# A change to a kernel

A Trainium2 kernel in Tile. Each change is traced through the code before it is run; then its result is given, and at the end why.

## The inputs

From the reference program:

~~~python
kernel_name = 'mk_prb_d2_jaxref_r8_e03c52'
~~~

The reference program's inputs, by name, type and shape:

~~~text
L0_attn_x: float32 [8, 512, 128]
L0_attn_W_q: float32 [128, 128]
L0_attn_W_dkv: float32 [128, 32]
L0_attn_W_uk: float32 [32, 128]
L0_attn_W_uv: float32 [32, 128]
L0_attn_W_o: float32 [128, 128]
L0_attn_ln_gamma: float32 [32]
L0_attn_ln_beta: float32 [32]
L0_ffn_Wg: float32 [128, 8]
L0_ffn_bg: float32 [8]
L0_ffn_W1: float32 [8, 128, 512]
L0_ffn_b1: float32 [8, 512]
L0_ffn_W2: float32 [8, 512, 128]
L0_ffn_b2: float32 [8, 128]
L1_attn_cons_vec: float32 [16]
L1_attn_Wq: float32 [128, 128]
L1_attn_bq: float32 [128]
L1_attn_Wk: float32 [128, 128]
L1_attn_bk: float32 [128]
L1_attn_Wv: float32 [128, 128]
L1_attn_bv: float32 [128]
L1_attn_cg_W: float32 [128, 16]
L1_attn_cg_b: float32 [16]
L1_attn_am_W: float32 [16, 16]
L1_attn_am_b: float32 [16]
L1_attn_ca_Win: float32 [128, 384]
L1_attn_ca_bin: float32 [384]
L1_attn_ca_Wout: float32 [128, 128]
L1_attn_ca_bout: float32 [128]
L1_attn_mc_Win: float32 [128, 384]
L1_attn_mc_bin: float32 [384]
L1_attn_mc_Wout: float32 [128, 128]
L1_attn_mc_bout: float32 [128]
L1_attn_Wo: float32 [128, 128]
L1_attn_bo: float32 [128]
L1_ffn_w1_w: float32 [512, 128]
L1_ffn_w1_s: float32 [512]
L1_ffn_w2_w: float32 [512, 128]
L1_ffn_w2_s: float32 [512]
L1_ffn_h1_w: float32 [512, 512]
L1_ffn_h1_s: float32 [512]
L1_ffn_h2_w: float32 [512, 512]
L1_ffn_h2_s: float32 [512]
L1_ffn_w3_w: float32 [128, 512]
L1_ffn_w3_s: float32 [128]
~~~

## The kernel

This version passes the check below. Parts that the changes do not touch are left out, as marked.

~~~python
import heapq
import math
from contextlib import ExitStack
import concourse.bass as bass
import concourse.tile as tile
from concourse import mybir
from concourse.bass import ts
from concourse.masks import make_identity
from concourse._compat import with_exitstack
F32 = mybir.dt.float32
FR = mybir.dt.float32r
BF16 = mybir.dt.bfloat16
# ... lines 13 to 16 left out
AX = mybir.AxisListType
PSUM = bass.MemoryType.PSUM
DRAM = bass.MemoryType.DRAM
P = 128
D = 128
NB = 8
T = 512
NT = NB * T
CB = T // P
E = 8
# ... lines 27 to 29 left out
NEG = -1e30
# ... lines 31 to 33 left out
BLK = 256
NBLK = 2 * NT // BLK + E
NSL = NBLK * BLK // P
NCH = NT // P
NW = 2 * HID + 2 * NH * D
R8, R32 = 24, 96
# ... lines 40 to 45 left out
L1B = {"cao": (0, 128), "mcq": (128, 128), "mck": (256, 128), "mcv": (384, 128), "mco": (512, 128), "wo": (640, 128)}
L1B_N = 768
COLS = {
    "gamma": (0, 1), "beta": (1, 1), "bq": (2, 1), "bk": (3, 1), "cgb": (4, 1), "amb": (5, 1),
    "caq": (6, 1), "cak": (7, 1), "mcq": (8, 1), "mck": (9, 1), "bv": (10, 1), "cav": (11, 1), "mcv": (12, 1),
    "cao": (13, 1), "mco": (14, 1), "bo": (15, 1), "w3s": (16, 1),
    "w1s": (17, 4), "w2s": (21, 4), "h1s": (25, 4), "h2s": (29, 4), "b2": (33, 8), "b1": (41, 32),
}
# ... lines 54 to 60 stand in the diff
MOE, MOE_END = 0.0, S0 * 8 - 110
SM = (MOE_END - MOE) / NBLK
L1 = S0 * 8 + 4
FFN, S1F = L1 + 1.0, 123.0
MEND = S0 * 7 + 10
def part(t, where, name, i=None, n=None):
    at, size = where[name]
    if i is not None:
        at, size = at + i * n, n
    return t[..., at : at + size]
def f(ap):
    return ap.bitcast(F32)
class Kernel:
    def __init__(self, ctx, tc, a):
        self.ctx, self.tc, self.nc, self.a = ctx, tc, tc.nc, a
# ... lines 76 to 86 left out
    def pool(self, stack, name, bufs, space=None, side="left"):
        if space is None:
            return stack.enter_context(self.tc.tile_pool(name=name, bufs=bufs, side=side, reuse_waits="tile"))
        return stack.enter_context(self.tc.tile_pool(name=name, bufs=bufs, space=space))
    def name(self, s):
        self.n += 1
        return f"{s}_{self.n}"
    def ps(self, tag="p"):
        return self.pp.tile([P, T], F32, tag=tag, name=self.name(tag))
    def tmp(self, tag, bufs, shape=(P, T), dt=F32):
        return self.wk.tile(list(shape), dt, tag=tag, name=self.name(tag), bufs=bufs)
# ... lines 98 to 102 left out
    def split_psum(self, hi, lo, x, bias=None):
        nc = self.nc
        if bias is None:
            nc.scalar.copy(hi, x)
            nc.vector.tensor_tensor(lo, x, f(hi), ALU.subtract)
        else:
            nc.scalar.activation(hi, x, AF.Identity, bias=bias)
            nc.vector.scalar_tensor_tensor(lo, x, bias, f(hi), ALU.add, ALU.subtract)
# ... lines 111 to 121 left out
    def statistics(self, xs, bufs=2):
# ... lines 123 to 150 left out
    def normalise(self, xn, x, mv, r):
        for j in range(CB):
            self.nc.vector.tensor_scalar(
                xn[:, j, :], x[:, j, :], mv[:, j, 0:1], r[:, j : j + 1], ALU.subtract, ALU.mult
            )
    def flipped(self, ctx):
        t = self.ps()
        for c in range(CB):
            self.nc.tensor.transpose(t[:, ts(c, P)], ctx[:, c, :], self.ident)
        return t
    def scatter(self, hl, d, key):
        at = 0 if key else P
        self.nc.sync.dma_start(out=d[at : at + 2 * P].rearrange("(a p) n -> p a n", p=P), in_=f(hl))
        at = 2 * P if key else 0
        self.nc.sync.dma_start(out=d[at : at + P], in_=f(hl[:, 0, :]))
    def gather8(self, u, dq, dk):
        qk = self.tmp("qk", QK, (P, 2, 2, T), FR)
        q, k = dq.rearrange("(r h) n -> r h n", h=16), dk.rearrange("(r h) n -> r h n", h=16)
        for i in range(4):
            h = slice(8 * u + 2 * i, 8 * u + 2 * i + 2)
            self.nc.sync.dma_start(out=f(qk[32 * i : 32 * i + R8, 0]), in_=q[:, h])
            self.nc.sync.dma_start(out=f(qk[32 * i : 32 * i + R8 + 2, 1]), in_=k[:, h])
        return qk
    def gather32(self, u, dq, dk):
        qk = self.tmp("qk", QK, (P, 2, 2, T), FR)
        q, k = dq.rearrange("(r h) n -> r h n", h=4), dk.rearrange("(r h) n -> r h n", h=4)
        self.nc.sync.dma_start(out=f(qk[:R32, 0]), in_=q[:, 2 * u : 2 * u + 2])
        self.nc.sync.dma_start(out=f(qk[: R32 + 2, 1]), in_=k[:, 2 * u : 2 * u + 2])
# ... lines 179 to 194 stand in the diff
        jobs = []
        if causal:
            full = [[(3, g, 0)] for g in range(2)] + [[(2, g, 0), (0, g, 384)] for g in range(2)]
            full += [[(1, 0, 0), (1, 1, 256)]]
        else:
            full = [[(c, g, 0)] for c in range(CB) for g in range(2)]
        for blocks in full:
            jobs += [(i, blocks) for i in range(4)]
        for n, (i, blocks) in enumerate(jobs):
            yield t0 + (t1 - t0) * n / len(jobs)
            rows = slice(32 * i, 32 * i + R8)
            s = self.ps1.tile([P, T], F32, tag="s1", name=self.name("s1"))
            for c, g, at in blocks:
                nk = (c + 1) * P if causal else T
                nc.tensor.matmul(
                    s[:, at : at + nk], lhsT=qk[rows, 0, g, ts(c, P)], rhs=qk[rows, 1, g, :nk], start=True, stop=True
                )
            for c, g, at in blocks:
                most = mx[:, c, 4 * g + i : 4 * g + i + 1]
                if causal:
                    nk = (c + 1) * P
                    nc.vector.tensor_tensor_reduce(
                        self.masked[:, :nk], s[:, at : at + nk], self.mask[:, T - nk :], 1.0, 2 * NEG,
                        ALU.add, ALU.max, most,
# ... lines 219 to 240 stand in the diff
        if causal:
            jobs = [[(0, g, 0)] for g in range(2)] + [[(1, g, 0), (3, g, 384)] for g in range(2)]
            jobs += [[(2, 0, 0), (2, 1, 256)]]
        else:
            jobs = [[(c, g, 0)] for c in range(CB) for g in range(2)]
        first, last = jobs[0][0], jobs[-1][-1]
        step = (t1 - t0) / len(jobs)
        def weigh(blocks, pt):
            assert self.owner[0] == owner
            for c, g, at in blocks:
                q0 = c * P if causal else 0
                for i in range(4):
                    nc.tensor.matmul(
                        pv[32 * i : 32 * i + 32, q0:], lhsT=v[:, c, 4 * u + i, 23 * g : 23 * g + 32],
                        rhs=pt[:, i, at : at + T - q0], start=(c, g, at) == first, stop=(c, g, at) == last,
                    )
        before = None
        for n, blocks in enumerate(jobs):
            pt = None
            for i in range(4):
                yield t0 + step * (n + i / 4)
                if pt is None:
                    pt = self.tmp("pt", 2, (P, 4, T))
                rows = slice(32 * i, 32 * i + R8 + 2)
                s = self.ps2.tile([P, T], F32, tag="s2", name=self.name("s2"))
                for c, g, at in blocks:
                    q0 = c * P if causal else 0
                    nc.tensor.matmul(
                        s[:, at : at + T - q0], lhsT=qk[rows, 1, g, ts(c, P)], rhs=qk[rows, 0, g, q0:],
                        start=True, stop=True,
                    )
                nc.scalar.activation(pt[:, i, :], s, AF.Exp, scale=scale)
                if i == 2 and before is not None:
                    weigh(*before)
            if causal:
                for c, g, at in blocks:
                    d = pt[:, :, at : at + P]
                    nc.gpsimd.affine_select(
                        out=d, in_=d, compare_op=ALU.is_ge, fill=0.0, base=0,
                        pattern=[[0, 4], [1, P]], channel_multiplier=-1,
                    )
            before = (blocks, pt)
# ... lines 283 to 318 stand in the diff
        yield t
        t = self.ps()
# ... lines 321 to 345 stand in the diff
        tv = tv.rearrange("p c (i g d) -> p c i g d", g=2, d=8)
        for g in range(2):
            self.nc.scalar.copy(v[:, c0 : c0 + n, :, 32 * g : 32 * g + 8], tv[:, :, :, g, :])
    def build(self):
        nc, a = self.nc, self.a
        const = self.pool(self.ctx, "const", 1)
        self.wk = self.pool(self.ctx, "wk", 2)
        self.ps1 = self.pool(self.ctx, "ps1", 2, PSUM)
        self.ps2 = self.pool(self.ctx, "ps2", 2, PSUM)
        self.pp = self.pool(self.ctx, "pp", 1, PSUM)
        self.ppv = self.pool(self.ctx, "ppv", 1, PSUM)
# ... lines 357 to 369 stand in the diff
        nc.scalar.dma_start(out=self.cols, in_=a["cols"])
        self.bg = const.tile([P, E], F32, name="bg")
        nc.scalar.dma_start(out=self.bg, in_=a["bg"].to_broadcast([P, E]))
        self.before = const.tile([P, E, E], F32, name="before")
        nc.gpsimd.memset(self.before, 1.0)
        nc.gpsimd.affine_select(
            out=self.before, in_=self.before, compare_op=ALU.is_gt, fill=0.0, base=0,
            pattern=[[1, E], [-1, E]], channel_multiplier=0,
        )
        self.dq = [dram.tile([R8 * 16, T], F32, name=f"dq{i}") for i in range(2)]
        self.dk = [dram.tile([(R8 + 2) * 16, T], F32, name=f"dk{i}") for i in range(2)]
        self.dq32 = [dram.tile([R32 * 4, T], F32, name=f"dq32{i}") for i in range(2)]
        self.dk32 = [dram.tile([(R32 + 2) * 4, T], F32, name=f"dk32{i}") for i in range(2)]
        self.xn = dram.tile([NT, D], F32, name="xn")
        self.wd = dram.tile([E * P, NW + NH + 1], F32, name="wd")
# ... lines 385 to 390 stand in the diff
            [self.weights()]
            + [self.l0_route(b) for b in range(NB)]
            + [self.l0_plan(), self.l0_experts()]
            + [s for b in range(NB) for s in self.l0_streams(b)]
            + [s for b in range(NB) for s in self.l1_streams(b)]
        )
    def weights(self):
        with ExitStack() as left, ExitStack() as right:
            yield -3000
            self.l1p = self.pool(left, "w1p", 1)
            self.lp = self.pool(right, "w0", 1, side="right")
            self.mp = self.pool(right, "moe", 2, side="right")
            self.wdg = self.lp.tile([P, 40], F32, name="wdg")
            self.nc.sync.dma_start(out=self.wdg, in_=self.a["wdg"])
            self.lat = self.lp.tile([P, NCH, LAT], F32, name="lat")
            self.best = self.lp.tile([P, NCH, E], F32, name="best")
            self.which = self.lp.tile([P, NCH, E], U32, name="which")
            yield ROUTE - 4
            self.l0_pools()
            yield ROUTE - 2
            self.constants()
            self.gates = self.l1p.tile([P, NCH, 2], F32, name="gates")
            self.slots = self.l1p.tile([P, NCH, 2], U32, name="slots")
            yield from self.l0_experts_pools()
            yield -30
            self.weight(self.wo0, self.a["wo0"])
            yield L1 - 130
            self.l1_pools()
            yield MEND
            right.close()
            yield from self.l1_ffn_pools(right)
# ... lines 422 to 427 stand in the diff
        nc.gpsimd.memset(self.v8[:, :, :, 40:41], 1.0)
        minus = self.tmp("t", 2)
        nc.vector.memset(minus[:32], -1.0)
        for i in range(2):
            nc.sync.dma_start(out=self.dk[i][R8 * 16 :], in_=minus[:32])
            nc.sync.dma_start(out=self.dk32[i][R32 * 4 :], in_=minus[:8])
    def l0_pools(self):
        nc, a = self.nc, self.a
        self.w0 = self.lp.tile([P, 2, L0W_N], FR, name="w0")
        self.weight(self.w0, a["l0w"])
        self.k0 = self.lp.tile([P, L0K_N], FR, name="k0")
# ... lines 439 to 442 left out
        nc.vector.tensor_tensor(self.k0[64:96], t[64:96, :L0K_N], f(self.k0[64:96]), ALU.subtract)
        self.rope = self.lp.tile([P, 2, T], F32, name="rope")
        nc.scalar.dma_start(out=self.rope, in_=a["rope"].rearrange("s p t -> p s t"))
    def l0_experts_pools(self):
        nc, a = self.nc, self.a
        for e in range(E):
            yield WEIGHTS + 5 * e
            we = self.mp.tile([P, NW + NH + 1], F32, tag="we", name=self.name("we"), bufs=3)
# ... lines 451 to 456 left out
            nc.gpsimd.tensor_copy(we[:, NW + NH :], self.col("b2", e))
            yield WEIGHTS + 5 * e + 8
            for n in range(2):
                nc.scalar.copy(wv[:, n, 0].bitcast(FR), wv[:, n, 1])
                nc.gpsimd.tensor_tensor(wv[:, n, 1].bitcast(FR), wv[:, n, 1], wv[:, n, 0], ALU.subtract)
            nc.gpsimd.dma_start(out=self.wd[e * P : (e + 1) * P], in_=we)
    def l0_streams(self, b):
        return [self.l0_prepare(b)] + [self.l0_unit(b, u) for u in range(2)] + [
            self.l0_softmax(b, u) for u in range(2)] + [self.l0_sum(b)]
    def l0_route(self, b):
        nc = self.nc
        t0 = ROUTE + SR * b
        cs = ts(b, CB)
        yield t0 - 2000
        x = self.mp.tile([P, CB, D], F32, tag="xin", name=self.name("xin"), bufs=7)
        nc.sync.dma_start(out=x, in_=self.a["x"].rearrange("(c p) d -> p c d", p=P)[:, cs, :])
        self.done["xin", b] = x
        yield ROUTE - 10 + b
        if b % 2 == 0:
            self.done["stats", b] = mv, r, _ = *self.statistics([x, self.done["xin", b + 1]], NB // 2), 0
            self.done["stats", b + 1] = mv, r, CB
        yield t0
        mv, r, i = self.done.pop(("stats", b))
        xn = self.mp.tile([P, CB, D], F32, tag="hi", name=self.name("xrow"), bufs=3)
        self.normalise(xn, x, mv[:, i : i + CB], r[:, i : i + CB])
        nc.sync.dma_start(out=self.xn[b * T : (b + 1) * T].rearrange("(c p) d -> p c d", p=P), in_=xn)
        t = self.ps2.tile([P, T], F32, tag="s2", name=self.name("s2"))
        for j in range(CB):
            nc.tensor.transpose(t[:, ts(j, P)], xn[:, j, :], self.ident)
        xt = self.mp.tile([P, T], F32, tag="xs", name=self.name("xt"), bufs=3)
        nc.scalar.copy(xt, t)
        if b == 0:
            self.done["x0", b] = xt
        yield t0 + SR
        t = self.ps("fy"[b % 2])
        tv = t[:, : CB * 40].rearrange("p (c n) -> p c n", n=40)
        for j in range(CB):
            nc.tensor.matmul(tv[:, j, :], lhsT=xt[:, ts(j, P)], rhs=self.wdg, start=True, stop=True)
        yield t0 + 2 * SR
        nc.vector.tensor_copy(self.lat[:, cs], tv[:, :, :LAT])
        lg = self.mp.tile([P, CB, E], F32, tag="lg", name=self.name("lg"))
        nc.vector.tensor_tensor(lg, tv[:, :, LAT:], self.bg.unsqueeze(1).to_broadcast([P, CB, E]), ALU.add)
# ... lines 499 to 502 left out
    def l0_plan(self):
        nc = self.nc
        vec, pool = nc.vector, nc.gpsimd
        def new(name, shape, dt=F32):
            return self.lp.tile([P] + list(shape), dt, name=name)
        def rising(name, n, step, base=0, per_row=0):
            t = new(name, (n,))
            pool.iota(
                t, pattern=[[step, n]], base=base, channel_multiplier=per_row, allow_small_or_imprecise_dtypes=True
            )
            return t
        yield ROUTE + 30
        rows, cols = rising("rows", P, 1), rising("cols80", NSL, P)
        blocks, fill = rising("blocks", NBLK, 1), rising("fill", NT // BLK, BLK)
        token = rising("token", NCH, P, -NT // 2, 1)
        own = rising("own", 1, 0, -P, 1)
        ones = new("ones", (P,), BF16)
        pool.memset(ones, 1.0)
        earlier = new("earlier", (P,), BF16)
        pool.affine_select(
            out=earlier, in_=ones, compare_op=ALU.is_gt, fill=0.0, base=0, pattern=[[1, P]], channel_multiplier=-1
        )
        sel = new("sel", (NCH + 1, E), BF16)
        pool.memset(sel[:, NCH:], 0.0)
# ... lines 527 to 534 stand in the diff
                blocks[:, :E].unsqueeze(1).to_broadcast([P, NCH, E]), ALU.is_equal,
            )
        vec.tensor_tensor(sel[:, :NCH], mark[:, 0], mark[:, 1], ALU.add)
        t = self.ps("f")
        pos = t[:, : (NCH + 1) * E].rearrange("p (c e) -> p c e", e=E)
        nc.tensor.matmul(
            t[:, : (NCH + 1) * E], lhsT=earlier, rhs=sel.rearrange("p c e -> p (c e)"), start=True, stop=False
        )
        for c in range(NCH):
            nc.tensor.matmul(
                pos[:, c + 1 :, :], lhsT=ones, rhs=sel[:, c : c + 1, :].to_broadcast([P, NCH - c, E]),
                start=False, stop=c == NCH - 1,
            )
        slot = new("slot", (NCH + 1, E))
        vec.tensor_copy(slot, pos)
        used = new("used", (E, NT // BLK))
        vec.tensor_tensor(
            used, slot[:, NCH, :].unsqueeze(2).to_broadcast([P, E, NT // BLK]),
            fill.unsqueeze(1).to_broadcast([P, E, NT // BLK]), ALU.is_gt,
        )
        size = new("size", (E,))
        vec.tensor_reduce(size, used, AX.X, ALU.add)
        below = new("below", (E, E))
        vec.tensor_tensor(below, self.before, size.unsqueeze(1).to_broadcast([P, E, E]), ALU.mult)
        first = new("first", (E,))
        vec.tensor_reduce(first, below, AX.X, ALU.add)
        slot = slot[:, :NCH]
# ... lines 562 to 565 left out
        slots = new("slots", (NCH, 2))
# ... lines 567 to 569 left out
        slots = slots.rearrange("p c k -> p (c k)")
# ... lines 571 to 615 left out
        total = new("total", (NCH,))
# ... lines 617 to 619 left out
    def l0_experts(self):
# ... lines 621 to 625 left out
            we = self.mp.tile([P, NW + NH + 1], FR, tag="we", name=self.name("we"), bufs=3)
            self.gathered(f(we), self.wd, self.experts[:, j : j + 1])
            xg = self.mp.tile([P, 2, D], F32, tag="xg", name=self.name("xg"))
# ... lines 629 to 645 left out
        step = SM / 2
        for n in range(2 * NBLK + LAG):
# ... lines 648 to 675 left out
            yield t0 + step * 0.5
            j, q = divmod(n - LAG, 2)
            we = fetched[j][0]
            if q == 0:
                y = self.ps("y")
            hi, lo = hs.pop(n - LAG)
            for i in range(2):
                at = 2 * HID + (2 * q + i) * D
                self.product(
                    y[:, :BLK], (we[:, at : at + D], we[:, at + HID : at + HID + D]),
                    (hi[:, ts(i, BLK)], lo[:, ts(i, BLK)]), start=q == 0 and i == 0, stop=q == 1 and i == 1,
# ... lines 687 to 689 left out
            yb = self.mp.tile([P, BLK], F32, tag="yb", name=self.name("yb"))
            nc.scalar.activation(yb, y[:, :BLK], AF.Identity, bias=f(we[:, NW + NH : NW + NH + 1]))
            yield t0 + step * 0.9
            t = self.ps()
            for i in range(2):
                nc.tensor.transpose(t[:, ts(i, P)], yb[:, ts(i, P)], self.ident)
            yt = self.mp.tile([P, 2, D], F32, tag="yt", name=self.name("yt"))
            nc.vector.tensor_copy(yt.rearrange("p a d -> p (a d)"), t[:, :BLK])
            nc.sync.dma_start(
                out=self.ys[j * BLK : (j + 1) * BLK].rearrange("(a p) d -> p a d", p=P), in_=yt
            )
            fetched.pop(j)
            turned.pop(j)
    def gathered(self, out, rows, index):
# ... lines 704 to 710 stand in the diff
            xt = self.tmp("xh", 2, dt=FR), self.tmp("xl", 2, dt=FR)
            self.split(*xt, x)
        else:
            yield t0 - 14
            x = self.tmp("xr", 2, (P, CB, D))
            nc.sync.dma_start(out=x, in_=self.xn[b * T : (b + 1) * T].rearrange("(c p) d -> p c d", p=P))
            yield t0 - 2
            xt = self.turned_rows(x)
            yield t0
# ... lines 720 to 729 stand in the diff
        yield tu
        qk = self.done.pop(("qk0", b, u))
        pv = yield from self.softmax8(qk, self.v8, (0, b), u, True, 1.0 / math.sqrt(8), tu, tu + U0)
# ... lines 733 to 739 stand in the diff
        t = self.flipped(ctx)
        hl = self.pair()
        self.split_psum(hl[:, 0, :], hl[:, 1, :], t)
        yield tu + U0 + 12
        t = self.ps()
        self.product(t, (self.wo0[:, 0], self.wo0[:, 1]), (hl[:, 0, :], hl[:, 1, :]))
        att = self.tmp("att", 1)
        nc.scalar.copy(att, t)
        self.done["att", b] = att
    def l0_sum(self, b):
        nc = self.nc
        t0 = S0 * b + S0
        yield t0 + 14
        x = self.tmp("xr", 2, (P, CB, D))
        nc.sync.dma_start(out=x, in_=self.a["x"].rearrange("(c p) d -> p c d", p=P)[:, ts(b, CB), :])
        yield t0 + 17
        att = self.done.pop(("att", b))
        t = self.ps()
        for j in range(CB):
            nc.tensor.transpose(t[:, ts(j, P)], att[:, ts(j, P)], self.ident)
        nc.vector.tensor_tensor(x, t.rearrange("p (c d) -> p c d", d=D), x, ALU.add)
        nc.sync.dma_start(out=self.x1[b].rearrange("(c p) d -> p c d", p=P), in_=x)
    def l0_latents(self, b, xt, t0):
        nc = self.nc
        lat = self.lat[:, ts(b, CB)]
        mv, r = self.statistics([lat])
        lc = self.tmp("lc", 1, (P, CB, LAT))
        nc.vector.tensor_tensor(lc, lat, mv[:, :, 0:1].to_broadcast([P, CB, LAT]), ALU.subtract)
        ln = self.tmp("ln", 1, (P, CB, 3, LAT))
        nc.vector.tensor_tensor(
            ln, lc.unsqueeze(2).to_broadcast([P, CB, 3, LAT]),
            r.unsqueeze(2).unsqueeze(3).to_broadcast([P, CB, 3, LAT]), ALU.mult,
        )
        yield t0 + 4
        p = self.ps()
# ... lines 775 to 778 left out
        p = self.ps()
# ... lines 780 to 783 left out
        t = self.ps()
        for j in range(CB):
            nc.tensor.transpose(t[:96, ts(j, P)], ln[:, j].rearrange("p a l -> p (a l)"), self.ident)
        full = self.tmp("t", 2)
        nc.scalar.activation(
            full[:96], t[:96], AF.Identity,
            bias=part(self.cols, COLS, "beta")[:96], scale=part(self.cols, COLS, "gamma")[:96],
        )
        lst = self.lp.tile([P, T], FR, tag="lst", name=self.name("lst"))
        nc.vector.tensor_copy(lst[:96], full[:96])
        nc.vector.tensor_tensor(lst[32:64], full[32:64], f(lst[32:64]), ALU.subtract)
        yield t0 + 12
        p = self.ps()
        nc.tensor.matmul(p, lhsT=part(self.k0, L0K, "wuk")[:96], rhs=lst[:96], start=True, stop=True)
        c = self.turned(p, 0)
        yield t0 + 13
        p = self.ps()
        nc.tensor.matmul(p, lhsT=part(self.k0, L0K, "wuks")[:96], rhs=lst[:96], start=True, stop=True)
        self.rotated(c, p, self.dk[b % 2], True)
        yield S0 * b + 5
        t = self.ps()
        for j in range(CB):
            nc.tensor.matmul(
                t[:, ts(j, P)], lhsT=lst[:96, ts(j, P)], rhs=part(self.k0, L0K, "wuv")[:96], start=True, stop=True
            )
        self.values8(self.v8, t, 0, CB, 0, D)
        self.owner[0] = 0, b
    def turned(self, p, j):
        c = self.tmp(("tc", "ts")[j], 1)
        self.nc.vector.tensor_tensor(c, p, self.rope[:, j, :], ALU.mult)
        return c
    def rotated(self, c, p, d, key):
        r = self.turned(p, 1)
        self.nc.gpsimd.tensor_tensor(c, c, r, ALU.add)
        hl = self.pair()
        self.split(hl[:, 0, :], hl[:, 1, :], c)
        self.scatter(hl, d, key)
    def l1_pools(self):
        nc, a = self.nc, self.a
        wp = self.l1p
        self.la = wp.tile([P, 2, L1A_N], FR, name="l1a")
# ... lines 825 to 832 stand in the diff
        nc.vector.scalar_tensor_tensor(
            self.bias[:, 0:1], part(self.cols, COLS, "cao"), CAUSAL_W, t[:, 0:1], ALU.mult, ALU.add
        )
        nc.vector.tensor_scalar(self.bias[:, 1:2], part(self.cols, COLS, "mco"), META_W, None, ALU.mult)
        am = wp.tile([16, P + 1], F32, name="am")
        nc.sync.dma_start(out=am, in_=a["am"])
        p = self.ps()
        nc.tensor.matmul(p[:, 0:1], lhsT=am[:, :P], rhs=am[:, P : P + 1], start=True, stop=True)
        nc.vector.tensor_tensor(t[:, 1:2], p[:, 0:1], part(self.cols, COLS, "amb"), ALU.add)
        nc.vector.tensor_tensor(t[:, 1:2], t[:, 1:2], part(self.cols, COLS, "cgb"), ALU.add)
        nc.vector.tensor_scalar(self.bias[:, 2:3], t[:, 1:2], 0.5, None, ALU.mult)
    def l1_ffn_pools(self, st):
        nc, a = self.nc, self.a
        fp = self.pool(st, "ffn", 2, side="right")
        self.fp = fp
        def stage():
            return fp.tile([P, 2 * T], F32, tag="fh", name=self.name("stage"), bufs=5)
        self.f12 = fp.tile([P, 2, 2 * HID], FR, name="f12", bufs=1)
        self.weight(self.f12, a["f12"], stage())
        self.fh = []
        for n in ("h1", "h2"):
            w = fp.tile([P, 2, NH, HID], FR, name=n, tag=n, bufs=1)
# ... lines 855 to 859 left out
                )
            self.fh.append(w)
        self.f3 = fp.tile([P, 2, NH * D], FR, name="f3", bufs=1)
        self.weight(self.f3, a["w3"].rearrange("(c p) d -> p c d", p=P), stage())
# ... lines 864 to 871 stand in the diff
    def l1w(self, name, hl):
        return part(self.la, L1A, name)[:, hl] if name in L1A else part(self.lb, L1B, name)[:, hl]
    def col(self, name, i=0):
        return part(self.cols, COLS, name, i, 1)
    def projected(self, name, x):
        p = self.ps()
        self.product(p, (self.l1w(name, 0), self.l1w(name, 1)), x)
        return p
    def biased_rows(self, name, x, d, key):
        p = self.projected(name, x)
        hl = self.pair()
        self.split_psum(hl[:, 0, :], hl[:, 1, :], p, self.col(name))
        self.scatter(hl, d, key)
# ... lines 885 to 888 left out
    def l1_prepare(self, b):
        nc = self.nc
        t0 = L1 + S1 * b
# ... lines 892 to 894 left out
        yg = self.tmp("hl", 3, (P, 2 * CB, D))
# ... lines 896 to 904 left out
        xn = yield from self.normalised(x, t0 - 82)
        xt = self.turned_rows(xn)
        self.done["x1", b] = xt
# ... lines 908 to 910 left out
        nc.scalar.activation(mod, p, AF.Tanh, bias=self.bias[:, 2:3], scale=0.5)
        nc.vector.tensor_scalar(mod, mod, 1.0, None, ALU.add)
        yield t0 - 64
        p = self.projected("wq", xt)
        nc.vector.scalar_tensor_tensor(mod, p, self.col("bq"), mod, ALU.add, ALU.mult)
        hl = self.pair()
        self.split(hl[:, 0, :], hl[:, 1, :], mod)
        self.scatter(hl, self.dq[b % 2], False)
        yield t0 - 62
        p = self.projected("wk", xt)
        hl = self.pair()
        self.split_psum(hl[:, 0, :], hl[:, 1, :], p, self.col("bk"))
        self.scatter(hl, self.dk[b % 2], True)
        for c in range(0, CB, 2):
            yield t0 + 1.5 + c
            p = self.ps()
            for j in range(2):
                self.product(
                    p[:, ts(j, 2 * D)], (xt[0][:, ts(c + j, P)], xt[1][:, ts(c + j, P)]),
                    (self.l1w("v", 0), self.l1w("v", 1)),
                )
            self.values8(self.v8, p, c, 2, 0, 2 * D)
# ... lines 933 to 939 stand in the diff
        self.biased_rows("caq", xt, self.dq32[0], False)
        yield t0 + 38
# ... lines 942 to 951 stand in the diff
        yield tu
        qk = self.done.pop(("qk1", b, u))
        pv = yield from self.softmax8(qk, self.v8, (1, b), u, False, 0.5 / math.sqrt(8), tu, tu + 33)
# ... lines 955 to 961 stand in the diff
        p = self.flipped(ctx)
# ... lines 963 to 998 stand in the diff
            kept = self.fp.tile([P, T], F32, tag="kept", name=self.name("kept"), bufs=1)
            nc.vector.scalar_tensor_tensor(kept, p, CAUSAL_W, self.done.pop(("mixed", b)), ALU.mult, ALU.add)
            s = self.fp.tile([P, 2, T], FR, tag="summed", name=self.name("summed"), bufs=1)
            self.split(s[:, 0, :], s[:, 1, :], kept)
            nc.gpsimd.tensor_scalar(kept, kept, 1.0 - META_W, self.bias[:, 1:2], ALU.mult, ALU.add)
            self.done["summed", b] = s
            self.done["kept", b] = kept
            return
        kept = self.done.pop(("kept", b))
        nc.vector.scalar_tensor_tensor(kept, p, META_W, kept, ALU.mult, ALU.add)
        hl = self.pair()
        self.split(hl[:, 0, :], hl[:, 1, :], kept)
        yield tu + 22
        p = self.projected("wo", (hl[:, 0, :], hl[:, 1, :]))
        acc = self.tmp("acc", 2)
        nc.scalar.activation(acc, p, AF.Identity, bias=self.col("bo"))
        self.done["acc1", b] = acc
    def meta_prepare(self, b):
        nc = self.nc
        t1 = L1 + S1 * (b + 1)
        yield t1 + 9
        s = self.done["summed", b]
        sx = (s[:, 0, :], s[:, 1, :])
        self.biased_rows("mcq", sx, self.dq32[1], False)
        yield t1 + 11
        self.biased_rows("mck", sx, self.dk32[1], True)
        yield t1 + 13
        p = self.ps()
        for j in range(CB):
            self.product(
# ... lines 1029 to 1035 stand in the diff
        acc = self.done.pop(("acc1", b))
        nc.gpsimd.tensor_tensor(acc, acc, self.done.pop(("ffn", b)), ALU.add)
        x = self.tmp("xr", 2, (P, CB, D))
        nc.sync.dma_start(out=x, in_=self.x1[b].rearrange("(c p) d -> p c d", p=P))
        yield L1 + S1 * b + 117 + S1
        t = self.ps()
        for j in range(CB):
            nc.tensor.transpose(t[:, ts(j, P)], acc[:, ts(j, P)], self.ident)
        nc.vector.tensor_tensor(x, t.rearrange("p (c d) -> p c d", d=D), x, ALU.add)
        nc.sync.dma_start(out=self.a["out"].rearrange("(c p) d -> p c d", p=P)[:, ts(b, CB), :], in_=x)
    def l1_ffn(self, b):
        nc = self.nc
        t0 = FFN + S1F * b
        step = S1F / 12
        def halves():
            return self.fp.tile([P, 2, T], FR, tag="fh", name=self.name("fh"), bufs=5)
        yield t0
        xt = self.done.pop(("x1", b))
        h = []
        for c in range(NH):
            w = self.f12
            yield t0 + step * c / 2
            p = self.ps("f")
            self.product(p, (w[:, 0, ts(c, P)], w[:, 1, ts(c, P)]), xt)
            u = self.tmp("t", 2)
            nc.scalar.activation(u, p, AF.Tanh, scale=self.half[:, 0, c : c + 1])
            nc.vector.scalar_tensor_tensor(u, u, 1.0, p, ALU.add, ALU.mult)
# ... lines 1063 to 1066 left out
            hl = halves()
            self.split(hl[:, 0, :], hl[:, 1, :], u)
            h.append(hl)
        for n, s in enumerate(("h1s", "h2s")):
# ... lines 1071 to 1083 left out
            for c in range(NH):
                hl = halves()
# ... lines 1086 to 1095 left out
        nc.scalar.activation(acc, p, AF.Identity, scale=self.col("w3s"))
# ... lines 1097 to 1120 left out
        at, size = where[name]
# ... lines 1122 to 1191 left out
~~~

## The check

Each version is built for the chip and then run in the instruction-level simulator with its race detector on. The run must end, and the outputs must be finite and agree with the reference within bounds. A version can fail by a data race, a semaphore race, a deadlock, NaN or inf, wrong values, a read of memory that it has not written, or a refusal by the build. The simulator fills memory that was never written with NaN and refuses most reads of bytes that still belong to an earlier tile. Tile gives a tile its slot at its first write; tiles of one tag take their slots in the order in which the code first writes them, while other ready work may be reordered; a deadlock over slots is found when the kernel is built.

## Change 1, to the kernel above

~~~diff
--- before.py
+++ after.py
@@ -54,7 +54,7 @@
 COLS_N = 73
 S0, S1 = 60.0, 110.0
 U0 = S0 / 2
-QK = 4
+QK = 5
 LAG = 2
 ROUTE, SR = -100.0, 3.5
 WEIGHTS = -80.0
@@ -179,16 +179,19 @@
         return qk
     def shift_rows(self, mx, m, t1):
         nc = self.nc
-        mh = self.tmp("mh", 2, (P, CB, 2, m), FR)
-        nc.vector.tensor_copy(mh[:, :, 0, :], mx)
-        nc.vector.tensor_tensor(mh[:, :, 1, :], mx, f(mh[:, :, 0, :]), ALU.subtract)
+        mh = self.tmp("mh", 2, (P, CB, 2, m))
+        nc.vector.tensor_copy(mh[:, :, 0, :].bitcast(FR), mx)
+        nc.vector.tensor_tensor(mh[:, :, 1, :], mx, mh[:, :, 0, :], ALU.subtract)
         yield t1 + 2
+        n = CB * 2 * m
         t = self.ps()
-        for c in range(CB):
-            nc.tensor.transpose(t[: 2 * m, ts(c, P)], f(mh[:, c].rearrange("p a m -> p (a m)")), self.ident)
-        sh = self.tmp("sh", 1, (16, T), FR)
-        nc.scalar.copy(sh[: 2 * m], t[: 2 * m])
-        return sh
+        nc.tensor.transpose(t[:n, :P], mh.rearrange("p c a m -> p (c a m)"), self.ident)
+        sh = self.tmp("sh", 2, (64, P))
+        nc.scalar.copy(sh[:n], t[:n, :P])
+        d = self.ds[self.n_ds % len(self.ds)][:n]
+        self.n_ds += 1
+        nc.sync.dma_start(out=d, in_=sh[:n])
+        return d
     def shifts8(self, qk, causal, t0, t1):
         nc = self.nc
         mx = self.tmp("mx", 2, (P, CB, 8))
@@ -219,22 +222,28 @@
                     )
                 else:
                     nc.vector.tensor_reduce(most, s, AX.X, ALU.max)
-        sh = yield from self.shift_rows(mx, 8, t1)
-        for j in range(2):
+        d = yield from self.shift_rows(mx, 8, t1)
+        d = d.rearrange("(c a g i) q -> a i g c q", a=2, g=2, i=4)
+        for a in range(2):
             for g in range(2):
-                nc.sync.dma_start(out=f(qk[R8 + j :: 32, 0, g, :]), in_=f(sh[8 * j + 4 * g : 8 * j + 4 * g + 4]))
-    def shifts32(self, qk, t0, t1):
-        nc = self.nc
-        mx = self.tmp("mx", 2, (P, CB, 2))
-        for n in range(8):
-            yield t0 + (t1 - t0) * n / 8
-            c, g = n // 2, n % 2
+                nc.sync.dma_start(out=f(qk[R8 + a :: 32, 0, g, :]).rearrange("i (c q) -> i c q", c=CB), in_=d[a, :, g])
+    def shifts32(self, qks, t0, t1):
+        nc = self.nc
+        mx = self.tmp("mx", 2, (P, CB, 4))
+        for n in range(16):
+            yield t0 + (t1 - t0) * n / 16
+            c, h = n // 4, n % 4
             s = self.ps1.tile([P, T], F32, tag="s1", name=self.name("s1"))
-            nc.tensor.matmul(s, lhsT=qk[:R32, 0, g, ts(c, P)], rhs=qk[:R32, 1, g, :], start=True, stop=True)
-            nc.vector.tensor_reduce(mx[:, c, g : g + 1], s, AX.X, ALU.max)
-        sh = yield from self.shift_rows(mx, 2, t1)
-        for g in range(2):
-            nc.sync.dma_start(out=f(qk[R32 : R32 + 2, 0, g, :]), in_=f(sh[g : g + 3 : 2]))
+            qk = qks[h // 2]
+            nc.tensor.matmul(s, lhsT=qk[:R32, 0, h % 2, ts(c, P)], rhs=qk[:R32, 1, h % 2, :], start=True, stop=True)
+            nc.vector.tensor_reduce(mx[:, c, h : h + 1], s, AX.X, ALU.max)
+        d = yield from self.shift_rows(mx, 4, t1)
+        d = d.rearrange("(c a u g) q -> u g a c q", a=2, u=2, g=2)
+        for u in range(2):
+            for g in range(2):
+                nc.sync.dma_start(
+                    out=f(qks[u][R32 : R32 + 2, 0, g, :]).rearrange("a (c q) -> a c q", c=CB), in_=d[u, g]
+                )
     def softmax8(self, qk, v, owner, u, causal, scale, t0, t1):
         nc = self.nc
         pv = self.ppv.tile([P, T], F32, tag="pv", name=self.name("pv"))
@@ -283,36 +292,48 @@
         yield t1 + step / 2
         weigh(*before)
         return pv
-    def softmax32(self, qk, v, owner, u, scale, t0, t1):
+    def softmax32(self, qks, v, owner, scale, t0, t1):
         nc = self.nc
         pv = self.ppv.tile([P, T], F32, tag="pv", name=self.name("pv"))
-        step = (t1 - t0) / 8
-        def weigh(c, pt):
+        step = (t1 - t0) / 16
+        total = self.fp.tile([P, 4, T], F32, tag="total", name=self.name("total"), bufs=1)
+        def weigh(c, pt, before):
             assert self.owner[owner[0]] == owner[1:]
-            for g in range(2):
+            for h in range(4):
                 nc.tensor.matmul(
-                    pv[64 * g : 64 * g + 64, :], lhsT=v[:, c, 2 * u + g, :], rhs=pt[:, 2 * (c % 2) + g, :],
+                    pv[32 * h : 32 * h + 32, :], lhsT=v[:, c, h, :], rhs=pt[:, h, :],
                     start=c == 0, stop=c == CB - 1,
                 )
-        before = None
-        pt = None
+            if c > 0:
+                for h in range(4):
+                    nc.gpsimd.tensor_tensor(total[:, h], before[:, h] if c == 1 else total[:, h], pt[:, h], ALU.add)
+        pts = []
         for c in range(CB):
-            for g in range(2):
-                yield t0 + step * (2 * c + g)
-                if c % 2 == 0 and g == 0:
+            pt = None
+            for h in range(4):
+                yield t0 + step * (4 * c + h)
+                if pt is None:
                     pt = self.tmp("pt", 2, (P, 4, T))
                 s = self.ps2.tile([P, T], F32, tag="s2", name=self.name("s2"))
+                qk = qks[h // 2]
                 nc.tensor.matmul(
-                    s, lhsT=qk[: R32 + 2, 1, g, ts(c, P)], rhs=qk[: R32 + 2, 0, g, :], start=True, stop=True
+                    s, lhsT=qk[: R32 + 2, 1, h % 2, ts(c, P)], rhs=qk[: R32 + 2, 0, h % 2, :], start=True, stop=True
                 )
-                nc.scalar.activation(pt[:, 2 * (c % 2) + g, :], s, AF.Exp, scale=scale)
-            if before is not None:
-                weigh(*before)
-            before = (c, pt)
+                nc.scalar.activation(pt[:, h, :], s, AF.Exp, scale=scale)
+                if h == 1 and c > 0:
+                    weigh(c - 1, pts[-1], pts[-2] if c > 1 else None)
+            pts.append(pt)
         yield t1 + 1
-        weigh(*before)
-        return pv
-    def weighted(self, pv, ctx, u, wide, t):
+        weigh(CB - 1, pts[-1], pts[-2])
+        yield t1 + 5
+        sums = self.ps()
+        for h in range(4):
+            nc.tensor.matmul(sums[32 * h : 32 * h + 32, :], lhsT=self.ones, rhs=total[:, h], start=True, stop=True)
+        r = self.fp.tile([P, T], F32, tag="r32", name=self.name("r32"), bufs=1)
+        nc.vector.reciprocal(r, sums)
+        nc.vector.tensor_tensor(r, pv, r, ALU.mult)
+        return r
+    def weighted(self, pv, ctx, u, t):
         nc = self.nc
         pvs = self.tmp("pvs", 1)
         nc.scalar.copy(pvs, pv)
@@ -321,25 +342,16 @@
         for c in range(CB):
             nc.tensor.transpose(t[:, ts(c, P)], pvs[:, ts(c, P)], self.ident)
         out = ctx[:, :, 64 * u : 64 * u + 64]
-        if wide:
-            tv = t.rearrange("p (c i s) -> p (c i) s", c=CB, s=32)
-            r = self.tmp("r", 2, (P, 4 * CB, 2))
-            nc.vector.reciprocal(r, tv[:, :, 8:18:9])
-            tv = t.rearrange("p (c i s) -> p c i s", c=CB, s=32)
-            out = out.rearrange("p c (i g d) -> p c i g d", g=2, d=8)
-            rv = r.rearrange("p (c i) g -> p c i g", c=CB)
-            for g in range(2):
-                nc.vector.tensor_tensor(
-                    out[:, :, :, g, :], tv[:, :, :, 9 * g : 9 * g + 8],
-                    rv[:, :, :, g : g + 1].to_broadcast([P, CB, 4, 8]), ALU.mult,
-                )
-        else:
-            tv = t.rearrange("p (c g s) -> p c g s", c=CB, s=64)
-            r = self.tmp("r", 2, (P, CB, 2))
-            nc.vector.reciprocal(r, tv[:, :, :, 32])
+        tv = t.rearrange("p (c i s) -> p (c i) s", c=CB, s=32)
+        r = self.tmp("r", 2, (P, 4 * CB, 2))
+        nc.vector.reciprocal(r, tv[:, :, 8:18:9])
+        tv = t.rearrange("p (c i s) -> p c i s", c=CB, s=32)
+        out = out.rearrange("p c (i g d) -> p c i g d", g=2, d=8)
+        rv = r.rearrange("p (c i) g -> p c i g", c=CB)
+        for g in range(2):
             nc.vector.tensor_tensor(
-                out.rearrange("p c (g d) -> p c g d", d=32), tv[:, :, :, :32],
-                r.unsqueeze(3).to_broadcast([P, CB, 2, 32]), ALU.mult,
+                out[:, :, :, g, :], tv[:, :, :, 9 * g : 9 * g + 8],
+                rv[:, :, :, g : g + 1].to_broadcast([P, CB, 4, 8]), ALU.mult,
             )
     def values8(self, v, t, c0, n, at, width):
         tv = t.rearrange("p (c w) -> p c w", w=width)[:, :n, at : at + D]
@@ -357,13 +369,6 @@
         dram = self.pool(self.ctx, "dram", 1, DRAM)
         self.ident = const.tile([P, P], F32, name="ident")
         make_identity(nc, self.ident)
-        self.mask = const.tile([P, T], F32, name="mask")
-        nc.gpsimd.memset(self.mask, 0.0)
-        nc.gpsimd.affine_select(
-            out=self.mask[:, T - P :], in_=self.mask[:, T - P :], compare_op=ALU.is_ge, fill=NEG, base=0,
-            pattern=[[-1, P]], channel_multiplier=1,
-        )
-        self.masked = const.tile([P, T], BF16, name="masked")
         self.minus_half = const.tile([P, 2 * CB], F32, name="minus_half")
         nc.gpsimd.memset(self.minus_half, -0.5)
         self.cols = const.tile([P, COLS_N], F32, name="cols")
@@ -385,6 +390,8 @@
         self.ys = dram.tile([NBLK * BLK, D], F32, name="ys")
         self.x1 = [dram.tile([T, D], F32, name=f"x1_{b}") for b in range(NB)]
         self.wo0 = const.tile([P, 2, D], FR, name="wo0")
+        self.ds = [dram.tile([64, P], F32, name=f"ds{i}") for i in range(4)]
+        self.n_ds = 0
         self.done = {}
         self.owner = {}
         self.run(
@@ -422,6 +429,13 @@
             yield 1e9
     def constants(self):
         nc = self.nc
+        self.mask = self.lp.tile([P, T], F32, name="mask")
+        nc.gpsimd.memset(self.mask, 0.0)
+        nc.gpsimd.affine_select(
+            out=self.mask[:, T - P :], in_=self.mask[:, T - P :], compare_op=ALU.is_ge, fill=NEG, base=0,
+            pattern=[[-1, P]], channel_multiplier=1,
+        )
+        self.masked = self.lp.tile([P, T], BF16, name="masked")
         self.v8 = self.l1p.tile([P, CB, 8, 55], F32, name="v8")
         nc.gpsimd.memset(self.v8, 0.0)
         nc.gpsimd.memset(self.v8[:, :, :, 8:9], 1.0)
@@ -527,8 +541,7 @@
         yield ROUTE + SR * (NB + 2)
         which = new("which2", (NCH, 2))
         vec.tensor_copy(which, self.which[:, :, :2])
-        two = new("two", (2, NCH, E))
-        mark = new("mark", (2, NCH, E))
+        two, mark = (self.mp.tile([P, 2, NCH, E], F32, tag="h", name=self.name("h")) for _ in range(2))
         for k in range(2):
             vec.tensor_tensor(
                 mark[:, k], which[:, :, k : k + 1].to_broadcast([P, NCH, E]),
@@ -704,7 +717,7 @@
         self.nc.gpsimd.indirect_dma_start(out, None, rows, bass.IndirectOffsetOnAxis(ap=index, axis=0))
     def l0_prepare(self, b):
         nc = self.nc
-        t0 = S0 * b - U0 - 16 - 20 if b else ROUTE + 7.5
+        t0 = S0 * b - U0 - 19 - 20 if b else ROUTE + 7.5
         if b == 0:
             yield t0
             x = self.done.pop(("x0", b))
@@ -720,10 +733,10 @@
         yield from self.l0_latents(b, xt, t0)
     def l0_unit(self, b, u):
         tu = S0 * b + U0 * u
-        yield tu - U0 - 16
+        yield tu - U0 - 19
         qk = self.gather8(u, self.dq[b % 2], self.dk[b % 2])
         self.done["qk0", b, u] = qk
-        yield from self.shifts8(qk, True, tu - U0 - 10, tu - 10)
+        yield from self.shifts8(qk, True, tu - U0 - 13, tu - 13)
     def l0_softmax(self, b, u):
         nc = self.nc
         tu = S0 * b + U0 * u
@@ -733,7 +746,7 @@
         if u == 0:
             self.done["ctx0", b] = self.tmp("ctx", 2, (P, CB, D))
         ctx = self.done["ctx0", b]
-        yield from self.weighted(pv, ctx, u, True, tu + U0 + 6)
+        yield from self.weighted(pv, ctx, u, tu + U0 + 6)
         if u == 0:
             return
         yield tu + U0 + 9
@@ -825,8 +838,7 @@
         for c0 in range(0, L1A_N, HID):
             n = min(HID, L1A_N - c0)
             self.weight(self.la[:, :, c0 : c0 + n], a["l1a"][:, c0 : c0 + n])
-        self.v32 = [wp.tile([P, CB, 4, 64], F32, name="v32c"), None]
-        nc.gpsimd.memset(self.v32[0], 1.0)
+        self.v32 = [wp.tile([P, CB, 4, 32], F32, name="v32c"), None]
         self.bias = wp.tile([P, 4], F32, name="bias")
         t = self.tmp("r", 2, (P, 2))
         nc.vector.tensor_scalar(t[:, 0:1], part(self.cols, COLS, "bv"), 1.0 - CAUSAL_W, None, ALU.mult)
@@ -864,8 +876,9 @@
         yield MEND + 2
         self.lb = fp.tile([P, 2, L1B_N], FR, name="l1b", bufs=1)
         self.weight(self.lb, a["l1b"], stage())
-        self.v32[1] = fp.tile([P, CB, 4, 64], F32, name="v32m", bufs=1)
-        nc.gpsimd.memset(self.v32[1], 1.0)
+        self.v32[1] = fp.tile([P, CB, 4, 32], F32, name="v32m", bufs=1)
+        self.ones = fp.tile([P, 32], F32, name="ones32", bufs=1)
+        nc.gpsimd.memset(self.ones, 1.0)
         self.half = fp.tile([P, 2, NH], F32, name="half", bufs=1)
         nc.vector.tensor_scalar(self.half[:, 0, :], part(self.cols, COLS, "w1s"), 0.5, None, ALU.mult)
         nc.vector.tensor_tensor(self.half[:, 1, :], self.half[:, 0, :], part(self.cols, COLS, "w2s"), ALU.mult)
@@ -933,7 +946,7 @@
             self.owner[0] = 1, b
             self.owner['c'] = (b,)
             nc.scalar.copy(
-                self.v32[0][:, c : c + 2, :, :32],
+                self.v32[0][:, c : c + 2],
                 p.rearrange("p (c w) -> p c w", c=2)[:, :, D:].rearrange("p c (h d) -> p c h d", d=32),
             )
         yield t0 + 36
@@ -942,10 +955,10 @@
         self.biased_rows("cak", xt, self.dk32[0], True)
     def l1_unit(self, b, u):
         tu = L1 + S1 * b + 33 * u
-        yield tu - 45
+        yield tu - 49
         qk = self.gather8(u, self.dq[b % 2], self.dk[b % 2])
         self.done["qk1", b, u] = qk
-        yield from self.shifts8(qk, False, tu - 40, tu - 8)
+        yield from self.shifts8(qk, False, tu - 43, tu - 11)
     def l1_softmax(self, b, u):
         nc = self.nc
         tu = L1 + S1 * b + 33 * u
@@ -955,7 +968,7 @@
         if u == 0:
             self.done["ctx1", b] = self.tmp("ctx", 2, (P, CB, D))
         ctx = self.done["ctx1", b]
-        yield from self.weighted(pv, ctx, u, True, tu + 39)
+        yield from self.weighted(pv, ctx, u, tu + 39)
         if u == 0:
             return
         yield tu + 43
@@ -963,36 +976,32 @@
         mixed = self.tmp("att", 1)
         nc.scalar.activation(mixed, p, AF.Identity, bias=self.bias[:, 0:1], scale=1.0 - CAUSAL_W)
         self.done["mixed", b] = mixed
-    def place32(self, kind, b, u):
-        t0 = L1 + S1 * b + 11 * u
+    def place32(self, kind, b):
+        t0 = L1 + S1 * b
         return t0 + 88 if kind == "c" else t0 + S1 + 66
     def streams32(self, kind, b):
-        return [self.unit32(kind, b, u) for u in range(2)] + [self.softmax_stream32(kind, b, u) for u in range(2)] + (
+        return [self.shifts_stream32(kind, b), self.softmax_stream32(kind, b)] + (
             [] if kind == "c" else [self.meta_prepare(b)])
-    def unit32(self, kind, b, u):
+    def shifts_stream32(self, kind, b):
         i = 0 if kind == "c" else 1
-        tu = self.place32(kind, b, u)
-        yield tu - 45
-        qk = self.gather32(u, self.dq32[i], self.dk32[i])
-        self.done["qk" + kind, b, u] = qk
-        ts_ = tu - 38
-        yield from self.shifts32(qk, ts_, ts_ + 9)
-    def softmax_stream32(self, kind, b, u):
-        nc = self.nc
-        tu = self.place32(kind, b, u)
+        tu = self.place32(kind, b)
+        yield tu - 47
+        qks = [self.gather32(u, self.dq32[i], self.dk32[i]) for u in range(2)]
+        self.done["qk" + kind, b] = qks
+        yield from self.shifts32(qks, tu - 40, tu - 20)
+    def softmax_stream32(self, kind, b):
+        nc = self.nc
+        tu = self.place32(kind, b)
         yield tu
-        qk = self.done.pop(("qk" + kind, b, u))
-        pv = yield from self.softmax32(qk, self.v32[0 if kind == "c" else 1], (kind, b), u, 1.0 / math.sqrt(32), tu, tu + 11)
-        if u == 0:
-            self.done["ctx" + kind, b] = self.tmp("ctx", 2, (P, CB, D))
-        ctx = self.done["ctx" + kind, b]
-        yield from self.weighted(pv, ctx, u, False, tu + 14)
-        if u == 0:
-            return
-        yield tu + 17
-        p = self.flipped(ctx)
+        qks = self.done.pop(("qk" + kind, b))
+        ctx = yield from self.softmax32(
+            qks, self.v32[0 if kind == "c" else 1], (kind, b), 1.0 / math.sqrt(32), tu, tu + 22
+        )
         hl = self.pair()
-        self.split_psum(hl[:, 0, :], hl[:, 1, :], p, self.col("cav" if kind == "c" else "mcv"))
+        bias = self.col("cav" if kind == "c" else "mcv")
+        nc.scalar.activation(hl[:, 0, :], ctx, AF.Identity, bias=bias)
+        nc.vector.scalar_tensor_tensor(hl[:, 1, :], ctx, bias, f(hl[:, 0, :]), ALU.add, ALU.subtract)
+        tu += 11
         yield tu + 19
         p = self.projected("cao" if kind == "c" else "mco", (hl[:, 0, :], hl[:, 1, :]))
         if kind == "c":
@@ -1029,7 +1038,7 @@
                 p[:, ts(j, P)], (s[:, 0, ts(j, P)], s[:, 1, ts(j, P)]), (self.l1w("mcv", 0), self.l1w("mcv", 1))
             )
         self.owner['m'] = (b,)
-        nc.scalar.copy(self.v32[1][:, :, :, :32], p.rearrange("p (c h d) -> p c h d", c=CB, d=32))
+        nc.scalar.copy(self.v32[1], p.rearrange("p (c h d) -> p c h d", c=CB, d=32))
     def l1_sum(self, b):
         nc = self.nc
         yield L1 + S1 * b + 114 + S1
~~~

### Trace

1. The hunks in order.
 - `QK` goes 4 to 5: tag `qk`, 8 KiB a slot.
 - `shift_rows`: one transpose of [128, n] and a store to a DRAM tile of `self.ds`; `sh` becomes (64, P), two slots.
 - `shifts8` reloads its shift rows from DRAM.
 - `shifts32` covers four heads on two `qk` tiles.
 - `softmax32`: four heads in one pass, new `total`, `sums`, `r32`.
 - `weighted` loses its narrow branch.
 - `mask` and `masked` leave `const` and become `self.lp` tiles made in `constants`.
 - Four `ds` tiles and the counter `n_ds` appear.
 - `two, mark` move to pool `mp`, tag `h`.
 - L0 and L1 unit times move earlier by 3 or 4.
 - `v32` shrinks to 32 columns; `ones32` is new in `fp`.
 - `streams32` becomes one shift stream and one softmax stream per kind.

2. Are the shift rows addressed correctly? `mh.rearrange("p c a m -> p (c a m)")` with m = 8 gives n = 64, row c·16 + a·8 + 4g + i. The view `"(c a g i) q -> a i g c q"` decodes that order, and `qk[R8 + a :: 32, 0, g, :]` names partitions 24+a, 56+a, 88+a, 120+a, four rows of 4×128. For m = 4, n = 32, row c·8 + a·4 + 2u + g matches `"(c a u g) q -> u g a c q"`, because `h = 2u + g` in `mx[:, c, h : h + 1]`. The low half is now stored without rounding to FR, but it is the residual of a value already split, so little can be lost. Both halves of `mh` are written before the transpose reads them. Indices agree.

3. Can a `ds` tile be overwritten too early? Four are used in turn, and both the store and the reloads are traced accesses of the same tile, so the dependence is tracked. Order does not rest on the sync queue.

4. `softmax32` with `pt` at two slots. c = 0: pt0 is written, no `weigh`. c = 1, h = 1: `weigh(0, pt0, None)`. c = 2, h = 0: pt2's first write needs pt0's slot, yet `weigh(1, pt1, pt0)`, which adds `before[:, h]`, is traced at c = 2, h = 1. Is that a cycle? The adds need pt0, pt1 and the slot of `total`; none depends on pt2. They run on GpSimd while the ScalarE write lacks a slot, and may be scheduled first. At c = 3 the slot of pt1 is freed by the same adds and by `weigh(1)`'s matmuls. The last trip adds pt3 after `yield t1 + 1`. Stalling is seen, but no cycle.

5. `pv`, one bank. The meta pass starts at 66 of a block, ends at 88, and reads `pv` last at `t1 + 5` = 93. The causal pass starts at 88; its first `pv` write is at 88 + 5·22/16 = 94.9. It reads last at 115, which is 5 of the next block; the next `softmax8` writes `pv` first at 4.125·1.5 = 6.2. Order holds. `total`: last read at 93, next first write at 88 + 9·1.375 = 100.4. That holds as well.

6. Owners and new operands. `weigh(CB - 1)` of the causal pass is at 88 + 23 = 111, and the next `owner['c']` is set at 111.5, so the assertion holds. `self.ones` is filled after `MEND + 2` = 432, long before 484 + 88. The vector product takes `pv` from PSUM and `r` from SBUF, so one PSUM input, as the Trainium skill's PSUM page requires. The four `sums` matmuls land in four quadrants of a bank, so their `start` flags do not clear each other. The result on partition 32h + d equals the old flipped layout.

7. `qk` slots. At 41 of an L1 block u1, the meta pair and the causal pair fill five. The next u0 asks at 61 and gets u1's slot after its last matmul near 65. That matmul does not depend on the new gather. A delay, not a deadlock.

8. `two, mark` under tag `h`: the other users of that tag are in left-out lines, so nothing is concluded. Space: the L0 phase grows by about 1 KiB and the ffn phase by about 10 KiB; the totals cannot be formed.

9. `mask` and `masked` now live in `self.lp`, opened by `self.lp = self.pool(right, "w0", 1, side="right")`. How long does that pool live? `yield MEND` then `right.close()`, with `MEND = S0 * 7 + 10` = 430. Then `l1_ffn_pools(right)` opens `ffn` on the same right side and writes `f12`, staging tiles and more.

10. Who uses the mask last? `shifts8` with `causal` true, reached from `l0_unit` alone. For b = 7, u = 1: tu = 420 + 30 = 450, and the call is `shifts8(qk, True, tu - U0 - 13, tu - 13)`, from 407 to 437. The causal `full` has 2 + 2 + 1 = 5 entries, times four i gives 20 jobs, at 407 + 1.5n. First trip n = 0 is at 407, middle n = 10 at 422, n = 15 at 429.5; n = 16 at 431, the last, n = 19, at 435.5. Jobs 16 to 19 carry blocks `(1, 0, 0), (1, 1, 256)`, each running `tensor_tensor_reduce` with output `self.masked[:, :nk]` and input `self.mask[:, T - nk :]`.

11. Does anything keep the pool open for them? The other `lp` users shown finish earlier: `l0_latents` for b = 7 makes its last step at `S0 * b + 5` = 425. The mask was in `const` before, held by `self.ctx`, so 430 was no limit on it. The 3-unit shift earlier brings the end to 437, still past 430. The eight reduces at 431 to 435.5 read `mask` and write `masked` after their pool has been given back and its bytes handed to `ffn` tiles. The merge loop `run` is left out, and the yields are plainly the times it sorts by.

12. Weighing. The shift layout, `pv` order, owners and `pt` stall close. The late use of `mask` does not: it lies in the traced order itself, so it is present on every schedule. The bytes belong to another pool's tiles, so the forecast is an access to memory that is no longer the tile's. A refusal by the builder of the same access, or for space in the ffn phase, ranks second.

Verdict before the run: it reads memory that it has not written, or goes out of bounds (chance of passing: 12 in 100).

### Result

The version deadlocked.

~~~text
DeadlockException: Deadlock detected!
Tile xr_554_2642 (needed by I-2643, InstDMACopy from kernel.py::729) is waiting for a slot of tag 'xr' of pool 'wk' (bufs=2); all of that tag's slots are held by xr_318_1667, xr_476_2311.
Tile xg_213_1221 (needed by I-1224, InstDMACopy from kernel.py::717) is waiting for a slot of tag 'xg' of pool 'moe' (bufs=2); all of that tag's slots are held by xg_148_989, xg_179_1096.
Tile lst_176_1084 (needed by I-1085, InstTensorCopy from kernel.py::806) is waiting for a slot of tag 'lst' of pool 'w0' (bufs=1); all of that tag's slots are held by lst_65_428.
Tile ln_620_2913 (needed by I-2914, InstTensorTensor from kernel.py::782) is waiting for a slot of tag 'ln' of pool 'wk' (bufs=1); all of that tag's slots are held by ln_374_1900.
Tile lc_855_3886 (needed by I-3887, InstTensorTensor from kernel.py::780) is waiting for a slot of tag 'lc' of pool 'wk' (bufs=1); all of that tag's slots are held by lc_619_2911.
Tile rs4_1098_4886 (needed by I-4887, InstTensorTensor from kernel.py::134) is waiting for a slot of tag 'rs4' of pool 'wk' (bufs=2); all of that tag's slots are held by rs4_618_2909, rs4_854_3884.
Tile mv4_1338_5875 (needed by I-5877, InstBNStatsAggregate from kernel.py::130) is waiting for a slot of tag 'mv4' of pool 'wk' (bufs=2); all of that tag's slots are held by mv4_1096_4875, mv4_852_3873.
Tile pt_224_1273 (needed by I-1277, InstActivation from kernel.py::281) is waiting for a slot of tag 'pt' of pool 'wk' (bufs=2); all of that tag's slots are held by pt_185_1118, pt_204_1187.
Tile s2_233_1306 (needed by I-1307, InstMatmult from kernel.py::277) is waiting for a slot of tag 's2' of pool 'ps2' (bufs=2); all of that tag's slots are held by s2_225_1274, s2_227_1283.
Tile we_245_1356 (needed by I-1359, InstDMACopy from kernel.py::717) is waiting for a slot of tag 'we' of pool 'moe' (bufs=3); all of that tag's slots are held by we_147_985, we_178_1092, we_212_1217.
[cut]
~~~

## Trying a fix

The message has `lst_176_1084` waiting for the one `lst` slot, held by `lst_65_428`; its list is cut. The change makes `t0` in `l0_prepare` 60b - 69. For b = 1 that is -9, so `yield t0 + 12` and `yield t0 + 13` fall at 3 and 4. Block 0 reads its `lst` last at `S0 * b + 5` = 5. The new `lst` needs that read; the read writes a `p` tile, whose first write must follow those of 3 and 4; the one at 3 reads the new `lst`. That is a cycle. Before, 6 and 7 followed 5. A repair by times alone, without a second slot, must put both projections after 5: the value step cannot precede the old `weigh` at 3, and a second slot costs space. The same earlier-or-later slip stands at `MEND` = 430, before the mask's last use at 435.5.

~~~diff
--- before.py
+++ after.py
@@ -63,5 +63,5 @@
 L1 = S0 * 8 + 4
 FFN, S1F = L1 + 1.0, 123.0
-MEND = S0 * 7 + 10
+MEND = S0 * 7 + 16
 def part(t, where, name, i=None, n=None):
     at, size = where[name]
@@ -806,9 +806,9 @@
         nc.vector.tensor_copy(lst[:96], full[:96])
         nc.vector.tensor_tensor(lst[32:64], full[32:64], f(lst[32:64]), ALU.subtract)
-        yield t0 + 12
+        yield t0 + 15
         p = self.ps()
         nc.tensor.matmul(p, lhsT=part(self.k0, L0K, "wuk")[:96], rhs=lst[:96], start=True, stop=True)
         c = self.turned(p, 0)
-        yield t0 + 13
+        yield t0 + 16
         p = self.ps()
         nc.tensor.matmul(p, lhsT=part(self.k0, L0K, "wuks")[:96], rhs=lst[:96], start=True, stop=True)
~~~

The key projections return to 6 and 7 of the preceding block, after its value matmuls at 5, so the `p` order no longer opposes the release of `lst`. Keys are stored at 60b - 53, still before the gather at 60b - 49. `MEND` = 436 follows the last mask use and leaves 49 units before the first FFN step at 485. A space total, a left-out user of tag `h`, or a second slot cycle in the L1 phase could still show; passing is somewhat likelier than not. Chance of passing: 66 in 100.

The patched version passed the check.

The run bears out the `lst` cause and the patch cures it, though it was not run on a chip. It gives up 3 units of the earlier start for the two key projections; `bufs=2` on `lst` would open the same circle too, at the cost of space. "old `weigh` at 3" is wrong for batch 0: it is 63 against `v8` at 65, for batch 1. "The same earlier-or-later slip" at `MEND` is unproven: that hunk had no run alone.

## Why change 1 failed

The check states the deciding rule: tiles of one tag are first written in code order, and `pp` holds one buffer of tag `p`. Where a tile of a one-slot tag is carried over from the previous batch and its last reader writes a `p` tile, that reader must therefore come ahead, in that order, of any `p` write that reads the tile's successor. The kernel before the change kept this by one unit: `wuv` at 5 preceded `wuk` at 6, so a late `lst` slot only delayed work.

The use of the mask after `right.close()` is no deadlock of this kind. Of tiles placed by offset that overlap, Tile keeps the first writes in program order, and each waits for the last use of the earlier tiles on its bytes.

On a chip. The build stops while the instructions are being ordered, so no program exists and nothing reaches a chip.

The trace in hindsight. Step 1 notes "L0 and L1 unit times move earlier by 3 or 4", but no later step ran the `l0_prepare` shift against `yield S0 * b + 5`. Steps 4, 5 and 7 tested slots only for `pt`, `pv`, `total` and `qk`. The `lst` tile, which names no `bufs` of its own, the one buffer of `pp`, and the times 3 and 4 for b = 1 against 5 for b = 0 would have pointed to the circle.

Steps 10 to 12 named another fault: `mask` and `masked` used from 431 to 435.5, after `right.close()` at 430. The times are right, but closing the pool does not hand over its bytes at once. A later `ffn` tile on those bytes waits for their last use, so "present on every schedule" in step 12 does not follow. The patched version moves `MEND` past that use as well, so its pass alone does not show whether the late use was harmless.

To carry over. When a change moves a stage of a software pipeline earlier, list each tile carried across iterations and find the older tile whose slot the new one takes. If that older tile's last reader writes a tile of some other tag, check that it still precedes, in code order, the new tile's readers that write tiles of that tag. First writes keep code order within a tag however many slots it has, so a shared tag with more than one slot needs the same check.
